# Four graph layers: sampled max pooling, two graph attentions, two-step masked attention

A Trainium2 kernel in raw Bass, and a series of changes to it. Each change is traced through the code, then its result is given.

Each graph passes through a sampled max-pooling layer, two graph-attention layers and a two-step masked attention layer, with a layer normalisation after each. SP loads adjacency and features, Pool gathers neighbour rows by indirect DMA, PE does projections, transposes and attention products into the PSUM buffers `low`, `high`, `side` and `spare`, ACT copies and applies activations, and the vector engine selects neighbours, adds and normalises. Work for the following one or two graphs (adjacency turning, counting, picking) is interleaved with the current graph inside loops that handle two graphs per trip. Cross-engine order comes from `Signal` semaphores whose `at(b, k)` gives the k-th raise of graph b. On the vector engine, `link` and `settle` place drains between dependent instructions.

## The inputs

The reference program's inputs, by name, type and shape:

~~~text
x: float32 [8, 1024, 128]
adj: int32 [8, 1024, 1024]
L0_gnn_W: float32 [256, 128]
L0_gnn_b: float32 [128]
L1_gnn_W: float32 [128, 128]
L1_gnn_b: float32 [128]
L1_gnn_a: float32 [256]
L2_gnn_W: float32 [128, 128]
L2_gnn_a: float32 [256, 1]
L3_gnn_att_W: float32 [128, 128]
L3_gnn_W0: float32 [128, 128]
L3_gnn_b0: float32 [128]
L3_gnn_W1: float32 [128, 128]
L3_gnn_b1: float32 [128]
~~~

## The kernel

This version passes the check below. Parts that the changes do not touch are left out, as marked.

~~~python
import concourse.bass as bass
from concourse import mybir
from contextlib import ExitStack
F32 = mybir.dt.float32
BF16 = mybir.dt.bfloat16
F32R = mybir.dt.float32r
I32 = mybir.dt.int32
U32 = mybir.dt.uint32
ALU = mybir.AluOpType
ACT = mybir.ActivationFunctionType
AX = mybir.AxisListType
P = 128
SAMPLES = 25
NEG_SLOPE = 0.2
EPS = 1e-5
GROUP = 4
PARTS = 3
HALF = 4
RING = 3
LOWEST = -3.0e38
MASKED = 1000.0
GATHERED = 20
GATHERED_FIRST = 13
PICKED = SAMPLES - GATHERED
PICKED_FIRST = SAMPLES - GATHERED_FIRST
X_PARTS = 2
CHUNKS = 2
RSQRT_GUESS = float(0x5f3759df)
class Signal:
    def __init__(self, ctx, nc, name, per, unit=1, ahead=0, first=None):
        self.sem = ctx.enter_context(nc.semaphore(name))
        self.per, self.unit, self.ahead = per, unit, ahead
        self.extra = 0 if first is None else first - per
    def at(self, b, k):
        extra = 0 if isinstance(b, int) and b == 0 else self.extra
        return b * (self.per * self.unit) + (k + self.ahead + extra) * self.unit
    def raised_by(self, instruction):
        return instruction.then_inc(self.sem, self.unit)
class Steps:
    def __init__(self, eng):
        self.settle = eng.drain
    def done(self, instruction):
        pass
    def link(self, instruction):
        self.settle()
FIRST_TILES = 12
FIRST_POOL = {3: 0, 7: 1, 11: 2, 15: 3, 19: 4, 23: 5}
FIRST_LISTS = 16
FIRST_FEEDS = {13: 0, 17: 1}
ATTENTION_PICKS = {2: 4, 4: 5, 6: 6}
FEED_PLACE = {0: 0, 1: 1, 2: 2, 3: 7}
FEED = {0: (1, 2), 1: (1, 3), 2: (2, 0), 3: (2, 1)}
SIDE = {"layer 0": [("keys", 1, 1)],
# ... lines 54 to 61 left out
def gathered_slots(b):
    return GATHERED_FIRST if isinstance(b, int) and b == 0 else GATHERED
def picked_slots(b):
    return SAMPLES - gathered_slots(b)
def tops(b):
    return -(-gathered_slots(b) // 8) * 8
def ring_tiles(i, tiles):
    return len(range(i, tiles, RING))
def exists(b, ahead, graphs, in_loop):
    return in_loop or b + ahead < graphs
def build_graph_layers(nc, x, adj, w0, b0, w1, b1, a1, w2, a2, watt, w3a, b3a, w3b, b3b, out):
    B, N, C = x.shape
    T = N // P
    PAIRS = T // 2
    G = N // GROUP
    GP = P // GROUP
    LOOPED = B - 2
    TOP = tops(1)
# ... lines 80 to 84 left out
    with ExitStack() as ctx:
        def sb(name, shape, dt=F32):
            return ctx.enter_context(nc.sbuf_tensor(name, shape, dt))
        def ps(name, shape, dt=F32):
            return ctx.enter_context(nc.psum_tensor(name, shape, dt))
        def signal(name, per, unit=1, ahead=0, first=None):
            return Signal(ctx, nc, name, per, unit, ahead, first)
# ... lines 92 to 101 left out
        gat_wt0 = sb("gat_wt0", [P, P])
        gat_a = [sb(f"gat_a{l}", [P, 2]) for l in range(2)]
        gat_srow = [sb(f"gat_srow{l}", [P, 2, P]) for l in range(2)]
        b1_row = sb("b1_row", [1, P])
        b1_col = sb("b1_col", [P, 1])
        score_bias = sb("score_bias", [P, 2])
        neg_score_bias = sb("neg_score_bias", [P, 2])
        watt_sb = sb("watt_sb", [P, P])
        w3_sb = [sb(f"w3_sb{l}", [P, P]) for l in range(2)]
        count_through = sb("count_through", [P, P], BF16)
        count_rest = sb("count_rest", [P, P], BF16)
        adj_in = sb("adj_in", [P, 2, N], I32)
        adj_bf = sb("adj_bf", [P, 2, N], BF16)
        adj_less_1 = sb("adj_less_1", [P, 2, N], BF16)
        adj_t = [sb(f"adj_t{i}", [P, T, N], BF16) for i in range(2)]
        degree = [sb(f"degree{i}", [P, T]) for i in range(2)]
        isolated = [sb(f"isolated{i}", [P, T]) for i in range(2)]
        connected = [sb(f"connected{i}", [P, T]) for i in range(2)]
        pool_floor = [sb(f"pool_floor{i}", [P, T]) for i in range(2)]
        keys = sb("keys", [P, 2, G])
        top_keys = sb("top_keys", [P, 2, TOP])
        top_int = sb("top_int", [P, 2, TOP], I32)
        top_base = sb("top_base", [P, 2, TOP], I32)
        top_bit = sb("top_bit", [P, GROUP, 2, TOP], I32)
        members = sb("members", [P, 2, GROUP, TOP])
        top_members = sb("top_members", [P, 2, TOP])
        missing = sb("missing", [P, 2, GATHERED])
        row_base = sb("row_base", [P, 1])
        row_f = sb("row_f", [P, 2, GATHERED])
        rows = sb("rows", [P, T, GATHERED], U32)
        gathered = sb("gathered", [P, RING, GATHERED * C])
        running = [sb(f"running{h}", [P, T, N // 2], BF16) for h in range(2)]
        hot = [sb(f"hot{c}", [P, T // CHUNKS, N // 2], F32R) for c in range(CHUNKS)]
        x_parts = [sb(f"x_part{i}", [P, T, C], F32R) for i in range(X_PARTS)]
# ... lines 136 to 146 left out
        bias_in = work[0:PARTS, 1, P:P + 4 * P].rearrange("p (b a c) -> p b a c", b=4, a=1)
        gat_w = [probs_t[:, 0, 0:P], gat_w1[:, :]]
        gat_wt = [gat_wt0[:, :], probs_t[:, 0, P:2 * P]]
        bias_rest = work[0:PARTS, 2, 0:4 * P].rearrange("p (b a c) -> p b a c", b=4, a=1)
        bias_part = work[0:PARTS, 2, 4 * P:6 * P].bitcast(BF16).rearrange("p (b a c) -> p b a c", b=4, a=1)
        gat_arep = [work[:, 0, l * 2 * P:(l + 1) * 2 * P].rearrange("p (h c) -> p h c", h=2) for l in range(2)]
        b1_rep = work[:, 1, 0:P]
        group_key_i = row_gain[:, 0:G].bitcast(I32)
        values = sb("values", [P, T, C + 1])
        head = xt[:, :].rearrange("p (t c) -> p t c", t=T)
        iso_row = work[0:1, 2, :]
        x_sum = sb("x_sum", [P, 2])
        value_sum = sb("value_sum", [1, C + 1])
        n_nodes = sb("n_nodes", [1, 1])
        top_score = sb("top_score", [P, 2])
        recip_diag = sb("recip_diag", [P, 2, P])
        neg_top = sb("neg_top", [P, 1])
        crest = sb("crest", [P, 1])
        row_shift = sb("row_shift", [P, 1])
# ... lines 166 to 195 left out
        weights = ctx.enter_context(nc.semaphore("weights"))
        consts = ctx.enter_context(nc.semaphore("consts"))
        counting = ctx.enter_context(nc.semaphore("counting"))
        reps_ready = ctx.enter_context(nc.semaphore("reps_ready"))
        setup_psum = ctx.enter_context(nc.semaphore("setup_psum"))
        setup_done = ctx.enter_context(nc.semaphore("setup_done"))
# ... lines 202 to 213 left out
        gathers_begun = ctx.enter_context(nc.semaphore("gathers_begun"))
        loads_begun = ctx.enter_context(nc.semaphore("loads_begun"))
# ... lines 216 to 244 left out
        xw_ready = signal("xw_ready", 4)
        logits_psum = signal("logits_psum", T)
        row_max = signal("row_max", T)
        att_exp = signal("att_exp", T)
        att_turned = signal("att_turned", T)
        att_t_ready = signal("att_t_ready", T)
        diag_ready = signal("diag_ready", T)
        att_heads = signal("att_heads", 4)
        att_tanh = signal("att_tanh", 4, ahead=1)
        block = ctx.enter_context(nc.Block())
        N_CONST = 9 + GROUP
        loads = [(w0_sb[:, :, :], w0.rearrange("(h p) o -> p h o", p=P)),
                 (gat_w[0], w1), (gat_w[1], w2),
                 (gat_a[0][:, :], a1.rearrange("(h p) -> p h", p=P)),
                 (gat_a[1][:, :], a2.rearrange("(h p) a -> p (h a)", p=P)),
                 (b1_row[:, :], b1.rearrange("(a c) -> a c", a=1)),
                 (b1_col[:, :], b1.rearrange("(p a) -> p a", a=1)),
                 (watt_sb[:, :], watt), (w3_sb[0][:, :], w3a), (w3_sb[1][:, :], w3b),
                 ] + [(bias_in[:, i, :, :], bias.rearrange("(a b c) -> a b c", a=1, b=1).to_broadcast([PARTS, 1, P]))
                      for i, bias in enumerate((b0, b1, b3a, b3b))]
        WEIGHTS_IN = 16 * len(loads)
        @block.sync
        def _(sp):
            def load_adj(b, t, freed=None, count=None):
                source = adj_tiles[b, t]
                if freed is not None:
                    sp.wait_ge(freed.sem, count)
                    sp.sem_inc(loads_begun, 1)
                adj_loaded[t % 2].raised_by(sp.dma_start(adj_in[:, t % 2, :], source))
            def load_next(b, t):
                load_adj(b, t, adj_converted, adj_converted.at(b, t - 1))
            def load_x(b, slot):
                if not (isinstance(b, int) and b < 2):
                    sp.wait_ge(out_stored.sem, out_stored.at(b - 1, 0))
                sp.dma_start(xs[slot][:, :, :], x_tiles[b]).then_inc(x_loaded[slot].sem, 16)
# ... lines 280 to 319 left out
        def _(pool):
            nc.gpsimd.memset(ident[:, :], 0.0).then_inc(consts, 1)
            nc.gpsimd.memset(pack_w[:, :], 0.0).then_inc(consts, 1)
            nc.gpsimd.memset(minus_one[:, :], -1.0).then_inc(consts, 1)
            nc.gpsimd.iota(group_key_i, pattern=[[-(1 << GROUP), G]], base=G << GROUP,
                           channel_multiplier=0).then_inc(consts, 1)
            pool.wait_ge(consts, 4)
            nc.gpsimd.affine_select(out=ident[:, :], in_=ident[:, :], compare_op=ALU.not_equal, fill=1.0,
                                    base=0, pattern=[[-1, P]], channel_multiplier=1).then_inc(consts, 1)
            for bit in range(GROUP):
                nc.gpsimd.affine_select(out=pack_w[:, :], in_=pack_w[:, :], compare_op=ALU.not_equal,
                                        fill=float(1 << bit), base=bit, pattern=[[GROUP, GP]],
                                        channel_multiplier=-1).then_inc(consts, 1)
                pool.wait_ge(consts, 6 + bit)
            nc.gpsimd.memset(value_sum[:, C:C + 1], float(N)).then_inc(consts, 1)
            nc.gpsimd.memset(n_nodes[:, :], float(N)).then_inc(consts, 1)
            steps = (count_through, 1), (count_rest, -1)
            for k, (table, step) in enumerate(steps):
                nc.gpsimd.memset(table[:, :], 2.0).then_inc(counting, 1)
            pool.wait_ge(counting, 2)
            for k, (table, step) in enumerate(steps):
                nc.gpsimd.affine_select(out=table[:, :], in_=table[:, :], compare_op=ALU.is_gt, fill=0.0, base=0,
                                        pattern=[[step, P]], channel_multiplier=-step).then_inc(counting, 1)
            pool.wait_ge(counting, 4)
            for k, (table, step) in enumerate(steps):
                nc.gpsimd.affine_select(out=table[:, :], in_=table[:, :], compare_op=ALU.not_equal, fill=1.0, base=0,
                                        pattern=[[step, P]], channel_multiplier=-step).then_inc(consts, 1)
            def gather(b, t):
                if t % 2 == 0:
                    pool.wait_ge(rows_ready.sem, rows_ready.at(b, t // 2 + 1))
                if t >= RING:
                    pool.wait_ge(rows_pooled.sem, rows_pooled.at(b, t - RING + 1))
                elif not (isinstance(b, int) and b == 0):
                    before = max(range(t, T, RING))
                    pool.wait_ge(rows_pooled.sem, rows_pooled.at(b, before + 1 - T))
                pool.sem_inc(gathers_begun, 1)
                for k in range(gathered_slots(b)):
                    rows_gathered[t % RING].raised_by(pool.indirect_dma_start(
                        out=gathered[:, t % RING, k * C:(k + 1) * C], out_offset=None, in_=x_rows,
                        in_offset=bass.IndirectOffsetOnAxis(ap=rows[:, t, k:k + 1], axis=0)))
            for t in range(T):
                gather(0, t)
            with pool.Fori(1, B) as b:
                for t in range(T):
                    gather(b, t)
        @block.scalar
        def _(act):
            def convert(b, slot, pair, graph, place):
                for t in (2 * pair, 2 * pair + 1):
                    act.wait_ge(adj_loaded[t % 2].sem, adj_loaded[t % 2].at(graph, place + 1))
                    adj_converted.raised_by(nc.scalar.activation(
                        adj_bf[:, t % 2, :], adj_in[:, t % 2, :], ACT.Copy,
                        accum_out=degree[slot][:, t:t + 1]))
            def narrow(b, t, place):
                act.wait_ge(adj_loaded[t % 2].sem, adj_loaded[t % 2].at(b, place + t // 2 + 1))
                if t >= 2:
                    act.wait_ge(logits_psum.sem, logits_psum.at(b, t - 1))
                adj_narrowed.raised_by(nc.scalar.activation(
                    adj_less_1[:, t % 2, :], adj_in[:, t % 2, :], ACT.Identity, bias=minus_one[:, 0:1]))
            def take_turned(b, slot, t):
                act.wait_ge(adj_turned.sem, adj_turned.at(b, t + 1))
                adj_t_ready.raised_by(nc.scalar.copy(adj_t[slot][:, :, t * P:(t + 1) * P], turn[:, :, :]))
            def take_count(b, h, j):
                act.wait_ge(count_psum.sem, count_psum.at(b, T * h + j + 1))
                if j == 0 and not (isinstance(b, int) and b == 0):
                    act.wait_ge(hot_ready.sem, hot_ready.at(b, (h - 1) * PICKED * CHUNKS))
                count_taken.raised_by(nc.scalar.copy(running[h][:, j, :], spare[:, :]))
            def feed(b, slot, layer, part, in_loop):
                ahead, pair = FEED[layer]
                if exists(b, ahead, B, in_loop):
                    if part == 0:
                        convert(b + ahead, (slot + ahead) % 2, pair, b, FEED_PLACE[layer])
                    else:
                        for t in (2 * pair, 2 * pair + 1):
                            take_turned(b + ahead, (slot + ahead) % 2, t)
            def take_xt(b, layer):
                if layer == 0 and not (isinstance(b, int) and b == 0):
                    act.wait_ge(x_normed.sem, x_normed.at(b, 0))
                for h in range(2):
                    act.wait_ge(x_turned.sem, x_turned.at(b, 2 * layer + h + 1))
                    xt_ready.raised_by(nc.scalar.activation(xt[:, halves[h]], low[:, halves[h]], ACT.Copy,
                                                            accum_out=x_sum[:, h:h + 1]))
            def norm_half(b, slot, layer):
                act.wait_ge(norm_scale.sem, norm_scale.at(b, layer + 1))
                for t in range(T // 2, T):
                    if layer == 3 and t == T - 1:
                        act.wait_ge(x_normed.sem, x_normed.at(b, 4))
                    last = nc.scalar.activation(xs[slot][:, t, :], xs[slot][:, t, :], ACT.Identity,
                                                scale=rstd[:, t:t + 1], bias=offset[:, t:t + 1])
                x_normed2.raised_by(last)
            def take_xw(b, step, src):
                for h in range(2):
                    tiles = slice(HALF * h, HALF * h + HALF)
                    act.wait_ge(xw_psum.sem, xw_psum.at(b, 2 * step + h + 1))
                    xw_ready.raised_by(nc.scalar.copy(values[:, tiles, 0:C], src[:, tiles, :]))
            def gat(b, slot, layer, in_loop):
# ... lines 416 to 428 left out
                for t in range(T):
                    if t % HALF == 0:
                        act.wait_ge(z_psum.sem, z_psum.at(b, 2 * l + t // HALF + 1))
                    last = nc.scalar.activation(values[:, t, 0:C], high_t[:, t, :], ACT.Copy,
                                                scale=values[:, t, C:C + 1])
# ... lines 434 to 448 left out
            def graph(b, slot, in_loop):
# ... lines 450 to 476 left out
                        att_t_ready.raised_by(nc.scalar.copy(probs_t[:, :, (t - 2) * P:(t - 1) * P], side_t))
                for h in range(2):
                    act.wait_ge(att_heads.sem, att_heads.at(b, h + 1))
                    att_tanh.raised_by(nc.scalar.activation(xt[:, halves[h]], low[:, halves[h]], ACT.Tanh))
                take_xw(b, 1, high_t)
                feed(b, slot, 3, 0, in_loop)
                act.wait_ge(att_tanh.sem, att_tanh.at(b, 2))
                act.wait_ge(xw_ready.sem, xw_ready.at(b, 4))
                for h in range(2):
                    tiles = slice(HALF * h, HALF * h + HALF)
                    act.wait_ge(att_heads.sem, att_heads.at(b, 2 + h + 1))
                    att_tanh.raised_by(nc.scalar.activation(head[:, tiles, :], low_t[:, tiles, :], ACT.Tanh))
                feed(b, slot, 3, 1, in_loop)
                norm_half(b, slot, 3)
                if exists(b, 2, B, in_loop):
                    for j in range(T):
                        take_count(b + 2, 0, j)
            def first_feed(b, pair):
                convert(b, b, pair, 0, b * T // 2 + pair - FIRST_TILES // 2)
                for t in (2 * pair, 2 * pair + 1):
                    take_turned(b, b, t)
# ... lines 498 to 530 left out
        def _(pe):
            def turn_adj(b, slot, t):
                pe.wait_ge(adj_converted.sem, adj_converted.at(b, t + 1))
                if not (isinstance(b, int) and b == 0 and t == 0):
                    pe.wait_ge(adj_t_ready.sem, adj_t_ready.at(b, t))
                for j in range(T):
                    last = nc.tensor.transpose(turn[:, j, :], adj_bf[:, t % 2, j * P:(j + 1) * P], ident_bf[:, :])
                adj_turned.raised_by(last)
            def pack(b, slot, pair):
# ... lines 540 to 547 left out
                packed_ready.raised_by(last)
            def spare_counted(b, h):
                pe.wait_ge(count_taken.sem, count_taken.at(b, T * h + T))
            def spare_maxed(b, q):
                pe.wait_ge(pick_maxed.sem, pick_maxed.at(b, q + 1))
            def spare_turned(b, t):
                pe.wait_ge(adj_t_ready.sem, adj_t_ready.at(b, t + 1))
            def count(b, slot, h, j):
                if j:
                    pe.wait_ge(count_taken.sem, count_taken.at(b, T * h + j))
                    nc.tensor.matmul(spare[:, :], count_rest[:, :], adj_t[slot][:, j - 1, halves[h]], start=False,
                                     stop=False, skip_group_check=True)
                count_psum.raised_by(nc.tensor.matmul(spare[:, :], count_through[:, :], adj_t[slot][:, j, halves[h]],
                                                      start=(j == 0), stop=(j == T - 1), skip_group_check=True))
            def pick(b, q):
                if q == 0:
                    pe.wait_ge(x_split.sem, x_split.at(b, 1))
                per = T // CHUNKS
                for c in range(CHUNKS):
                    pe.wait_ge(hot_ready.sem, hot_ready.at(b, CHUNKS * q + c + 1))
                    for j in range(per):
                        m = per * c + j
                        for part in range(X_PARTS):
                            last = nc.tensor.matmul(spare[:, :], x_parts[part][:, m, :], hot[c][:, j, :],
                                                    start=(m == 0 and part == 0),
                                                    stop=(m == T - 1 and part == X_PARTS - 1))
                    hot_used.raised_by(last)
            def feed_pair(b, slot, pair):
                turn_adj(b, slot, 2 * pair)
                turn_adj(b, slot, 2 * pair + 1)
                pack(b, slot, pair)
            def feed(b, slot, layer, in_loop):
                ahead, pair = FEED[layer]
                if exists(b, ahead, B, in_loop):
                    feed_pair(b + ahead, (slot + ahead) % 2, pair)
            def add_bias(dst, i):
                for h in range(2):
                    nc.tensor.matmul(dst[:, HALF * h:HALF * h + HALF, :], ones_bf[:, :],
                                     bias_parts[:, i, :, :].to_broadcast([PARTS, HALF, P]),
                                     start=True, stop=False, skip_group_check=True)
            def project(dst, w, tiles, biased):
                for t in tiles:
                    last = nc.tensor.matmul(dst[:, t, :], xt[:, t * P:(t + 1) * P], w, start=not biased,
                                            stop=True, skip_group_check=True)
                return last
# ... lines 593 to 665 left out
            def graph(b, slot, in_loop):
                pe.wait_ge(x_loaded[slot].sem, x_loaded[slot].at(b, 2 - slot))
                if not (isinstance(b, int) and b == 0):
                    pe.wait_ge(att_tanh.sem, att_tanh.at(b, 0))
                turn_x(b, slot, 0)
                pe.wait_ge(rows_ready.sem, rows_ready.at(b, PAIRS))
                for t in range(T):
                    last = nc.tensor.transpose(side[0:1, t * P:(t + 1) * P], isolated[slot][:, t:t + 1],
                                               ident[:, :])
                iso_turned.raised_by(last)
                pe.wait_ge(xt_ready.sem, xt_ready.at(b, 2))
                add_bias(low_t, 0)
                project(low_t, w0_sb[:, 0, :], range(T), True)
                for h in range(2):
                    tiles = range(4 * h, 4 * h + 4)
                    pe.wait_ge(rows_pooled.sem, rows_pooled.at(b, 4 * h + 4))
                    for t in tiles:
                        last = nc.tensor.transpose(high[:, t * P:(t + 1) * P], pooled[:, t, :], ident[:, :])
                    pooled_turned.raised_by(last)
                    pe.wait_ge(pooled_t_ready.sem, pooled_t_ready.at(b, h + 1))
                    for t in tiles:
                        last = nc.tensor.matmul(low_t[:, t, :], pooled_t[:, t * P:(t + 1) * P], w0_sb[:, 1, :],
                                                start=False, stop=True, skip_group_check=True)
# ... lines 689 to 697 left out
                    pe.wait_ge(xt_ready.sem, xt_ready.at(b, 6 + h + 1))
                    last = nc.tensor.matmul(high[:, halves[h]], watt_sb[:, :], xt[:, halves[h]], start=True,
                                            stop=True)
                q_psum.raised_by(last)
                add_bias(low_t, 2)
                for h in range(2):
                    xw_psum.raised_by(project(low_t, w3_sb[0][:, :], range(HALF * h, HALF * h + HALF), True))
                pe.wait_ge(q_ready.sem, q_ready.at(b, 1))
                pe.wait_ge(xw_ready.sem, xw_ready.at(b, 2))
                def first_step(h, tiles):
                    for m in tiles:
                        last = nc.tensor.matmul(low[:, halves[h]], values[:, m, 0:C], probs_t[:, m, halves[h]],
                                                start=(m == 0), stop=(m == T - 1))
                    return last
                for t in range(T + 2):
                    if t < T:
                        if t >= 2:
                            pe.wait_ge(att_exp.sem, att_exp.at(b, t - 1))
                        pe.wait_ge(adj_narrowed.sem, adj_narrowed.at(b, t + 1))
                        for half in halves:
                            nc.tensor.matmul((low, high)[t % 2][:, half], queries[:, t * P:(t + 1) * P],
                                             xt[:, half], start=True, stop=False, skip_group_check=True)
                        for half in halves:
                            last = nc.tensor.matmul((low, high)[t % 2][:, half], ident_masked[:, :],
                                                    adj_less_1[:, t % 2, half], start=False, stop=True,
                                                    skip_group_check=True)
                        logits_psum.raised_by(last)
                    if t == T:
                        pe.wait_ge(att_exp.sem, att_exp.at(b, T - 1))
                    if t >= T:
                        first_step(0, range(2 * (t - T), 2 * (t - T) + 2))
                    if t >= 2:
                        pe.wait_ge(diag_ready.sem, diag_ready.at(b, t - 1))
                        if t >= 3:
                            pe.wait_ge(att_t_ready.sem, att_t_ready.at(b, t - 2))
                        for m in range(T):
                            last = nc.tensor.matmul(side_t[:, m, :], work[:, (t - 2) % 3, m * P:(m + 1) * P],
                                                    recip_diag[:, t % 2, :], start=True, stop=True)
                        att_turned.raised_by(last)
                    if t in ATTENTION_PICKS and exists(b, 1, B, in_loop):
                        spare_maxed(b + 1, ATTENTION_PICKS[t] - 1)
                        pick(b + 1, ATTENTION_PICKS[t])
                att_heads.raised_by(first_step(0, range(4, T)))
                pe.wait_ge(att_t_ready.sem, att_t_ready.at(b, T))
                att_heads.raised_by(first_step(1, range(T)))
                if exists(b, 1, B, in_loop):
                    spare_maxed(b + 1, 6)
                    pick(b + 1, 7)
                add_bias(high_t, 3)
                for h in range(2):
                    pe.wait_ge(att_tanh.sem, att_tanh.at(b, h + 1))
                    xw_psum.raised_by(project(high_t, w3_sb[1][:, :], range(HALF * h, HALF * h + HALF), True))
                if exists(b, 1, B, in_loop):
                    spare_maxed(b + 1, 7)
                    pick(b + 1, 8)
                pe.wait_ge(xw_ready.sem, xw_ready.at(b, 4))
                for t in range(T):
                    for m in range(T):
                        last = nc.tensor.matmul(low_t[:, t, :], probs_t[:, m, t * P:(t + 1) * P], values[:, m, 0:C],
                                                start=(m == 0), stop=(m == T - 1))
                    if t % HALF == HALF - 1:
                        att_heads.raised_by(last)
                if exists(b, 1, B, in_loop):
                    spare_maxed(b + 1, 8)
                    feed(b, slot, 3, in_loop)
                    if exists(b, 2, B, in_loop):
                        spare_turned(b + 2, 3)
                    pick(b + 1, 9)
                    if exists(b, 2, B, in_loop):
                        spare_maxed(b + 1, 9)
                        for j in range(T):
                            count(b + 2, slot, 0, j)
            pe.wait_ge(consts, N_CONST)
            pe.wait_ge(setup_done, 1)
            for pair in range(3):
                feed_pair(0, 0, pair)
            pe.wait_ge(weights, WEIGHTS_IN)
            pe.wait_ge(reps_ready, 1)
            for l in range(2):
# ... lines 777 to 786 left out
                                            gat_arep[l][:, h, :], start=True, stop=True)
            last.then_inc(setup_psum, 1)
            pe.wait_ge(setup_done, 3)
            spare_turned(0, 5)
            for j in range(T):
                count(0, 0, 0, j)
            spare_counted(0, 0)
            feed_pair(0, 0, 3)
            spare_turned(0, T - 1)
            for j in range(T):
                count(0, 0, 1, j)
            spare_counted(0, 1)
            for q in range(2 * PICKED_FIRST):
                if q:
                    spare_maxed(0, q - 1)
                pick(0, q)
                if q in FIRST_FEEDS:
                    spare_maxed(0, q)
                    feed_pair(1, 1, FIRST_FEEDS[q])
                    spare_turned(1, 2 * FIRST_FEEDS[q] + 1)
            spare_maxed(0, 2 * PICKED_FIRST - 1)
            for j in range(T):
                count(1, 1, 0, j)
            with pe.Fori(0, LOOPED // 2) as two:
                graph(two * 2, 0, True)
# ... lines 812 to 815 left out
        def _(dve):
            steps = Steps(dve)
            done, settle, link = steps.done, steps.settle, steps.link
            def bc(ap, shape):
                return ap.to_broadcast(shape)
            def top_lists(dst, src, count):
                for k in range(0, count, 8):
                    if k:
# ... lines 824 to 830 left out
            def find_keys(b, slot, pair):
                two = slice(2 * pair, 2 * pair + 2)
                dve.wait_ge(packed_ready.sem, packed_ready.at(b, pair + 1))
                nc.vector.tensor_scalar(isolated[slot][:, two], degree[slot][:, two], 0.0, None, ALU.is_equal)
                nc.vector.tensor_scalar(connected[slot][:, two], degree[slot][:, two], 0.0, None, ALU.is_gt)
# ... lines 836 to 844 left out
            def find_members(b, slot, pair):
# ... lines 846 to 868 left out
                if pair == PAIRS - 1:
                    dve.wait_ge(rows_ready.sem, rows_ready.at(b, PAIRS))
                    link(nc.vector.tensor_scalar(row_base[:, :], row_base[:, :], float(N), None, ALU.add))
            def pool_tile(b, slot, t):
                ring = rows_gathered[t % RING]
                n = gathered_slots(b)
                dve.wait_ge(ring.sem, ring.at(b, (t // RING + 1) * n))
                if t == 0 and not (isinstance(b, int) and b == 0):
                    dve.wait_ge(pooled_turned.sem, pooled_turned.at(b, 0))
                link(nc.vector.tensor_reduce(
                    pooled[:, t, :], gathered[:, t % RING, 0:n * C].rearrange("p (k c) -> p c k", k=n), AX.X, ALU.max))
# ... lines 880 to 882 left out
            def side_work(b, slot, place, in_loop):
                stages = {"keys": find_keys, "members": find_members, "pool": pool_tile}
                for stage, ahead, i in SIDE[place]:
                    if exists(b, ahead, B, in_loop):
                        stages[stage](b + ahead, (slot + ahead) % 2, i)
            def split_x(b, slot):
                dve.wait_ge(x_loaded[slot].sem, x_loaded[slot].at(b, 2 - slot))
                if not (isinstance(b, int) and b == 0):
                    dve.wait_ge(hot_used.sem, hot_used.at(b, 0))
                link(nc.vector.tensor_copy(x_parts[0][:, :, :], xs[slot][:, :, :]))
                x_split.raised_by(nc.vector.tensor_tensor(x_parts[1][:, :, :], xs[slot][:, :, :],
                                                          x_parts[0][:, :, :].bitcast(F32), ALU.subtract))
            def make_hot(b, q):
                h, s = divmod(q, picked_slots(b))
                per = T // CHUNKS
                for c in range(CHUNKS):
                    dve.wait_ge(count_taken.sem, count_taken.at(b, T * h + per * (c + 1)))
                    if q or not (isinstance(b, int) and b == 0):
                        dve.wait_ge(hot_used.sem, hot_used.at(b, CHUNKS * (q - 1) + c + 1))
                    hot_ready.raised_by(nc.vector.tensor_scalar(
                        hot[c][:, :, :], running[h][:, per * c:per * (c + 1), :],
                        float(2 * (gathered_slots(b) + s) + 1), None, ALU.is_equal))
            def max_pick(b, q):
                h, s = divmod(q, picked_slots(b))
                settle()
                dve.wait_ge(hot_used.sem, hot_used.at(b, CHUNKS * (q + 1)))
                if s == 0:
                    pick_maxed.raised_by(nc.vector.tensor_copy(best_t[:, halves[h]], spare[:, :]))
                else:
                    pick_maxed.raised_by(nc.vector.tensor_tensor(best_t[:, halves[h]], best_t[:, halves[h]],
                                                                 spare[:, :], ALU.max))
            def half_stats(slot, h):
                for t in range(HALF * h, HALF * h + HALF):
                    done(nc.vector.bn_stats(stats[:, t, :], xs[slot][:, t, :]))
            def layer_norm(slot):
                settle()
                for t in range(T):
                    done(nc.vector.bn_aggr(moments[:, t, :], stats[:, t, :]))
                settle()
                link(nc.vector.tensor_scalar(spread[:, :], moments[:, :, 1], EPS, None, ALU.add))
                link(nc.vector.tensor_scalar(guess[:, :], spread[:, :].bitcast(I32), 1, None,
                                             ALU.logical_shift_right))
                link(nc.vector.tensor_scalar(rstd[:, :].bitcast(I32), guess[:, :], -1.0, RSQRT_GUESS,
                                             ALU.mult, ALU.add))
                for _ in range(3):
                    link(nc.vector.tensor_tensor(error[:, :], rstd[:, :], rstd[:, :], ALU.mult))
                    link(nc.vector.scalar_tensor_tensor(out=error[:, :], in0=error[:, :], scalar=-0.5,
                                                        in1=spread[:, :], op0=ALU.mult, op1=ALU.mult))
                    link(nc.vector.scalar_tensor_tensor(out=rstd[:, :], in0=error[:, :], scalar=1.5,
                                                        in1=rstd[:, :], op0=ALU.add, op1=ALU.mult))
                norm_scale.raised_by(nc.vector.scalar_tensor_tensor(
                    out=offset[:, :], in0=moments[:, :, 0], scalar=-1.0, in1=rstd[:, :],
                    op0=ALU.mult, op1=ALU.mult))
                for t in range(T // 2):
                    last = nc.vector.tensor_scalar(xs[slot][:, t, :], xs[slot][:, t, :], moments[:, t, 0:1],
                                                   rstd[:, t:t + 1], ALU.subtract, ALU.mult)
                x_normed.raised_by(last)
            def gat(b, slot, layer, in_loop):
# ... lines 941 to 950 left out
                col_row_read.raised_by(nc.vector.tensor_reduce(top_score[:, 1:2], high, AX.X, ALU.max))
                dve.wait_ge(row_psum.sem, row_psum.at(b, layer))
                link(nc.vector.tensor_reduce(top_score[:, 0:1], low, AX.X, ALU.max))
                link(nc.vector.tensor_scalar(neg_top[:, :], top_score[:, 1:2], -1.0, neg_score_bias[:, l:l + 1],
                                             ALU.mult, ALU.add))
                dve.wait_ge(cols_psum.sem, cols_psum.at(b, layer))
                cols = side[:, 0:2 * T].rearrange("p (t h) -> p h t", h=2)
                done(nc.vector.tensor_scalar(col_gap[:, :], cols[:, 1, :], score_bias[:, l:l + 1], neg_top[:, 0:1],
# ... lines 959 to 963 left out
                shifts_ready.raised_by(nc.vector.tensor_scalar(col_shift[:, :], crest[:, :], NEG_SLOPE - 1.0, None,
                                                               ALU.mult))
                dve.wait_ge(row_gain_ready.sem, row_gain_ready.at(b, layer))
                for j in range(T):
                    gat_probs.raised_by(nc.vector.scalar_tensor_tensor(
# ... lines 969 to 974 left out
                for t in range(0, T, 2):
                    dve.wait_ge(gat_heads.sem, gat_heads.at(b, (l * T + t) // 2 + 1))
                    gat_recip.raised_by(nc.vector.reciprocal(recip[:, t:t + 2], heads[:, t:t + 2, C]))
                for h in range(2):
                    tiles = slice(4 * h, 4 * h + 4)
                    dve.wait_ge(elu_ready.sem, elu_ready.at(b, 2 * l + h + 1))
                    link(nc.vector.scalar_tensor_tensor(out=xs[slot][:, tiles, :], in0=relu_part[:, tiles, :],
                                                        scalar=-1.0, in1=xs[slot][:, tiles, :],
# ... lines 983 to 988 left out
            def graph(b, slot, in_loop):
                flat = xs[slot][:, :, :].rearrange("p t c -> p (t c)")
                side_work(b, slot, "layer 0", in_loop)
                for h in range(2):
                    dve.wait_ge(pooled_turned.sem, pooled_turned.at(b, h + 1))
                    pooled_t_ready.raised_by(nc.vector.tensor_tensor(pooled_t[:, halves[h]], high[:, halves[h]],
                                                                     best_t[:, halves[h]], ALU.max))
                for h in range(2):
                    dve.wait_ge(sage_psum.sem, sage_psum.at(b, h + 1))
                    link(nc.vector.scalar_tensor_tensor(out=flat[:, halves[h]], in0=low[:, halves[h]], scalar=0.0,
                                                        in1=flat[:, halves[h]], op0=ALU.max, op1=ALU.add))
# ... lines 1000 to 1008 left out
                for t in range(T + 1):
                    if t < T:
                        dve.wait_ge(logits_psum.sem, logits_psum.at(b, t + 1))
                        row_max.raised_by(nc.vector.tensor_reduce(neg_max[:, t:t + 1], (low, high)[t % 2], AX.X,
                                                                  ALU.max, negate=True))
                    if t >= 1:
                        dve.wait_ge(att_exp.sem, att_exp.at(b, t))
                        link(nc.vector.reciprocal(recip[:, t - 1:t], row_sum[:, t - 1:t]))
                        if t >= 3:
                            dve.wait_ge(att_turned.sem, att_turned.at(b, t - 2))
                        diag_ready.raised_by(nc.vector.tensor_scalar(
                            recip_diag[:, (t + 1) % 2, :], ident[:, :], recip[:, t - 1:t], None, ALU.mult))
# ... lines 1021 to 1023 left out
                side_work(b, slot, "steps", in_loop)
                if picks:
                    max_pick(b + 1, 7)
                    make_hot(b + 1, 8)
                side_work(b, slot, "last step", in_loop)
                if picks:
                    max_pick(b + 1, 8)
                    make_hot(b + 1, 9)
                for h in range(2):
                    dve.wait_ge(att_tanh.sem, att_tanh.at(b, 2 + h + 1))
                    link(nc.vector.tensor_tensor(
                        flat[:, halves[h]], flat[:, halves[h]],
                        head[:, HALF * h:HALF * h + HALF, :].rearrange("p t c -> p (t c)"), ALU.add))
                    half_stats(slot, h)
                layer_norm(slot)
                if picks:
                    max_pick(b + 1, 9)
                side_work(b, slot, "end", in_loop)
            x_normed.raised_by(nc.vector.memset(row_base[:, :], 0.0))
            dve.wait_ge(consts, N_CONST)
            settle()
            dve.wait_ge(setup_done, 1)
            for pair in range(2):
                find_keys(0, 0, pair)
                find_members(0, 0, pair)
            dve.wait_ge(weights, WEIGHTS_IN)
            for l in range(2):
                for h in range(2):
# ... lines 1052 to 1082 left out
            for t in range(len(FIRST_POOL), T):
                pool_tile(0, 0, t)
            dve.wait_ge(setup_done, 3)
            with dve.Fori(0, LOOPED // 2) as two:
                graph(two * 2, 0, True)
# ... lines 1088 to 1090 left out
_INS = ['x', 'adj', 'L0_gnn_W', 'L0_gnn_b', 'L1_gnn_W', 'L1_gnn_b', 'L1_gnn_a', 'L2_gnn_W', 'L2_gnn_a',
        'L3_gnn_att_W', 'L3_gnn_W0', 'L3_gnn_b0', 'L3_gnn_W1', 'L3_gnn_b1']
def kernel(**inputs):
# ... lines 1094 to 1099 left out
    for name in _INS:
        a = _np.ascontiguousarray(inputs[name])
        arrays[f"in_{name}_dram"] = a
        args.append(nc.dram_tensor(f"in_{name}_dram", a.shape, _mybir.dt.from_np(a.dtype), kind="ExternalInput").ap())
    out = nc.dram_tensor("out_0_dram", inputs["x"].shape, _mybir.dt.float32, kind="ExternalOutput").ap()
# ... lines 1105 to 1108 left out
~~~

## The check

Each version is built for the chip and then run in the instruction-level simulator with its race detector on. The run must end, and the outputs must be finite and agree with the reference within bounds. A version can fail by a data race (a PSUM bank conflict among them), a semaphore race, a deadlock, NaN or inf, wrong values, a read of memory that it has not written, or a refusal by the build. The simulator fills memory that was never written with NaN and refuses most reads of bytes that still belong to an earlier tile.

## Change 1, to the kernel above

This one passes the check and is taken as given; a later change starts from it.

~~~diff
--- before.py
+++ after.py
@@ -108,6 +108,7 @@
         neg_score_bias = sb("neg_score_bias", [P, 2])
         watt_sb = sb("watt_sb", [P, P])
         w3_sb = [sb(f"w3_sb{l}", [P, P]) for l in range(2)]
+        pad = sb('pad', [P, 28])
         count_through = sb("count_through", [P, P], BF16)
         count_rest = sb("count_rest", [P, P], BF16)
         adj_in = sb("adj_in", [P, 2, N], I32)
@@ -123,7 +124,7 @@
         top_int = sb("top_int", [P, 2, TOP], I32)
         top_base = sb("top_base", [P, 2, TOP], I32)
         top_bit = sb("top_bit", [P, GROUP, 2, TOP], I32)
-        members = sb("members", [P, 2, GROUP, TOP])
+        members = keys[:, :, 0:GROUP * TOP].rearrange("p i (g k) -> p i g k", g=GROUP)
         top_members = sb("top_members", [P, 2, TOP])
         missing = sb("missing", [P, 2, GATHERED])
         row_base = sb("row_base", [P, 1])
@@ -357,6 +358,7 @@
                     rows_gathered[t % RING].raised_by(pool.indirect_dma_start(
                         out=gathered[:, t % RING, k * C:(k + 1) * C], out_offset=None, in_=x_rows,
                         in_offset=bass.IndirectOffsetOnAxis(ap=rows[:, t, k:k + 1], axis=0)))
+                    pool.drain()
             for t in range(T):
                 gather(0, t)
             with pool.Fori(1, B) as b:
@@ -393,8 +395,6 @@
                         for t in (2 * pair, 2 * pair + 1):
                             take_turned(b + ahead, (slot + ahead) % 2, t)
             def take_xt(b, layer):
-                if layer == 0 and not (isinstance(b, int) and b == 0):
-                    act.wait_ge(x_normed.sem, x_normed.at(b, 0))
                 for h in range(2):
                     act.wait_ge(x_turned.sem, x_turned.at(b, 2 * layer + h + 1))
                     xt_ready.raised_by(nc.scalar.activation(xt[:, halves[h]], low[:, halves[h]], ACT.Copy,
@@ -483,9 +483,8 @@
                 act.wait_ge(att_tanh.sem, att_tanh.at(b, 2))
                 act.wait_ge(xw_ready.sem, xw_ready.at(b, 4))
                 for h in range(2):
-                    tiles = slice(HALF * h, HALF * h + HALF)
                     act.wait_ge(att_heads.sem, att_heads.at(b, 2 + h + 1))
-                    att_tanh.raised_by(nc.scalar.activation(head[:, tiles, :], low_t[:, tiles, :], ACT.Tanh))
+                    att_tanh.raised_by(nc.scalar.activation(xt[:, halves[h]], low[:, halves[h]], ACT.Tanh))
                 feed(b, slot, 3, 1, in_loop)
                 norm_half(b, slot, 3)
                 if exists(b, 2, B, in_loop):
~~~

## Change 2, on top of change 1

~~~diff
--- before.py
+++ after.py
@@ -108,7 +108,6 @@
         neg_score_bias = sb("neg_score_bias", [P, 2])
         watt_sb = sb("watt_sb", [P, P])
         w3_sb = [sb(f"w3_sb{l}", [P, P]) for l in range(2)]
-        pad = sb('pad', [P, 28])
         count_through = sb("count_through", [P, P], BF16)
         count_rest = sb("count_rest", [P, P], BF16)
         adj_in = sb("adj_in", [P, 2, N], I32)
@@ -124,7 +123,7 @@
         top_int = sb("top_int", [P, 2, TOP], I32)
         top_base = sb("top_base", [P, 2, TOP], I32)
         top_bit = sb("top_bit", [P, GROUP, 2, TOP], I32)
-        members = keys[:, :, 0:GROUP * TOP].rearrange("p i (g k) -> p i g k", g=GROUP)
+        members = sb("members", [P, 2, GROUP, TOP])
         top_members = sb("top_members", [P, 2, TOP])
         missing = sb("missing", [P, 2, GATHERED])
         row_base = sb("row_base", [P, 1])
@@ -154,7 +153,6 @@
         b1_rep = work[:, 1, 0:P]
         group_key_i = row_gain[:, 0:G].bitcast(I32)
         values = sb("values", [P, T, C + 1])
-        head = xt[:, :].rearrange("p (t c) -> p t c", t=T)
         iso_row = work[0:1, 2, :]
         x_sum = sb("x_sum", [P, 2])
         value_sum = sb("value_sum", [1, C + 1])
@@ -252,6 +250,8 @@
         diag_ready = signal("diag_ready", T)
         att_heads = signal("att_heads", 4)
         att_tanh = signal("att_tanh", 4, ahead=1)
+        head_turned = signal("head_turned", 2)
+        head_added = signal("head_added", 2)
         block = ctx.enter_context(nc.Block())
         N_CONST = 9 + GROUP
         loads = [(w0_sb[:, :, :], w0.rearrange("(h p) o -> p h o", p=P)),
@@ -358,7 +358,6 @@
                     rows_gathered[t % RING].raised_by(pool.indirect_dma_start(
                         out=gathered[:, t % RING, k * C:(k + 1) * C], out_offset=None, in_=x_rows,
                         in_offset=bass.IndirectOffsetOnAxis(ap=rows[:, t, k:k + 1], axis=0)))
-                    pool.drain()
             for t in range(T):
                 gather(0, t)
             with pool.Fori(1, B) as b:
@@ -675,6 +674,8 @@
                 pe.wait_ge(xt_ready.sem, xt_ready.at(b, 2))
                 add_bias(low_t, 0)
                 project(low_t, w0_sb[:, 0, :], range(T), True)
+                if not (isinstance(b, int) and b == 0):
+                    pe.wait_ge(head_added.sem, head_added.at(b, 0))
                 for h in range(2):
                     tiles = range(4 * h, 4 * h + 4)
                     pe.wait_ge(rows_pooled.sem, rows_pooled.at(b, 4 * h + 4))
@@ -703,7 +704,7 @@
                     xw_psum.raised_by(project(low_t, w3_sb[0][:, :], range(HALF * h, HALF * h + HALF), True))
                 pe.wait_ge(q_ready.sem, q_ready.at(b, 1))
                 pe.wait_ge(xw_ready.sem, xw_ready.at(b, 2))
-                def first_step(h, tiles):
+                def attend(h, tiles):
                     for m in tiles:
                         last = nc.tensor.matmul(low[:, halves[h]], values[:, m, 0:C], probs_t[:, m, halves[h]],
                                                 start=(m == 0), stop=(m == T - 1))
@@ -724,7 +725,7 @@
                     if t == T:
                         pe.wait_ge(att_exp.sem, att_exp.at(b, T - 1))
                     if t >= T:
-                        first_step(0, range(2 * (t - T), 2 * (t - T) + 2))
+                        attend(0, range(2 * (t - T), 2 * (t - T) + 2))
                     if t >= 2:
                         pe.wait_ge(diag_ready.sem, diag_ready.at(b, t - 1))
                         if t >= 3:
@@ -736,9 +737,9 @@
                     if t in ATTENTION_PICKS and exists(b, 1, B, in_loop):
                         spare_maxed(b + 1, ATTENTION_PICKS[t] - 1)
                         pick(b + 1, ATTENTION_PICKS[t])
-                att_heads.raised_by(first_step(0, range(4, T)))
+                att_heads.raised_by(attend(0, range(4, T)))
                 pe.wait_ge(att_t_ready.sem, att_t_ready.at(b, T))
-                att_heads.raised_by(first_step(1, range(T)))
+                att_heads.raised_by(attend(1, range(T)))
                 if exists(b, 1, B, in_loop):
                     spare_maxed(b + 1, 6)
                     pick(b + 1, 7)
@@ -750,12 +751,13 @@
                     spare_maxed(b + 1, 7)
                     pick(b + 1, 8)
                 pe.wait_ge(xw_ready.sem, xw_ready.at(b, 4))
-                for t in range(T):
-                    for m in range(T):
-                        last = nc.tensor.matmul(low_t[:, t, :], probs_t[:, m, t * P:(t + 1) * P], values[:, m, 0:C],
-                                                start=(m == 0), stop=(m == T - 1))
-                    if t % HALF == HALF - 1:
-                        att_heads.raised_by(last)
+                for h in range(2):
+                    att_heads.raised_by(attend(h, range(T)))
+                for h in range(2):
+                    pe.wait_ge(att_tanh.sem, att_tanh.at(b, 2 + h + 1))
+                    for t in range(HALF * h, HALF * h + HALF):
+                        last = nc.tensor.transpose(high[:, t * P:(t + 1) * P], xt[:, t * P:(t + 1) * P], ident[:, :])
+                    head_turned.raised_by(last)
                 if exists(b, 1, B, in_loop):
                     spare_maxed(b + 1, 8)
                     feed(b, slot, 3, in_loop)
@@ -1029,10 +1031,9 @@
                     max_pick(b + 1, 8)
                     make_hot(b + 1, 9)
                 for h in range(2):
-                    dve.wait_ge(att_tanh.sem, att_tanh.at(b, 2 + h + 1))
-                    link(nc.vector.tensor_tensor(
-                        flat[:, halves[h]], flat[:, halves[h]],
-                        head[:, HALF * h:HALF * h + HALF, :].rearrange("p t c -> p (t c)"), ALU.add))
+                    dve.wait_ge(head_turned.sem, head_turned.at(b, h + 1))
+                    link(head_added.raised_by(nc.vector.tensor_tensor(
+                        flat[:, halves[h]], flat[:, halves[h]], high[:, halves[h]], ALU.add)))
                     half_stats(slot, h)
                 layer_norm(slot)
                 if picks:
~~~

The change computes the second attention step transposed into low, turns its tanh back through high with new signals head_turned and head_added, and undoes the members view, pad and drain. Two things are to be checked: whether every rewrite of high waits for its last reader, and whether xt is not overwritten until projections and transposes have read it, given that take_xt has no x_normed wait.

`project(high_t, w3_sb[1][:, :], ...)` fills `high`, and the ACT copies of `take_xw(b, 1, high_t)` read it. PE passes `xw_ready.at(b, 4)` before the second step's `attend`, so its later transposes into `high` follow both copies. Their readers are the two vector additions, each behind `head_turned.at(b, h + 1)` and each raising `head_added`. With two raises per graph, `head_added.at(b, 0)` is `2 * b`: both additions of the preceding graph are over before the pooled transposes write `high`.

The second tanh writes `xt` behind the third and fourth `att_heads`, which PE raises after both projections that read `xt`. The Trainium skill's page "TensorE: Matmul & The Clock Gate" states that matmuls complete in program order, so those reads are over. The transposes wait for the matching `att_tanh`, and the next `turn_x` stands behind them, so `x_turned` in `take_xt` covers their reads.

ACT reaches that tanh after `convert`, which waits on `adj_loaded`; `take_turned` comes later, so PE's new wait closes no circle. `members` is again a tensor and `pad` is gone, which restores the kernel's SBUF allocations.

Verdict: it passes the check.

Result: the version passed the check.

## Change 3, on top of change 2

~~~diff
--- before.py
+++ after.py
@@ -674,8 +674,6 @@
                 pe.wait_ge(xt_ready.sem, xt_ready.at(b, 2))
                 add_bias(low_t, 0)
                 project(low_t, w0_sb[:, 0, :], range(T), True)
-                if not (isinstance(b, int) and b == 0):
-                    pe.wait_ge(head_added.sem, head_added.at(b, 0))
                 for h in range(2):
                     tiles = range(4 * h, 4 * h + 4)
                     pe.wait_ge(rows_pooled.sem, rows_pooled.at(b, 4 * h + 4))
~~~

The change removes the tensor engine's wait on head_added before a graph's pooled transposes write high. Two things are to be checked: whether the wait on xt_ready, through norm_half and norm_scale, places the previous graph's vector reads of high before those transposes, and whether no earlier instruction in the next graph writes high ahead of that ordering.

The two `tensor_tensor` additions read `high[:, halves[h]]`, and `link` puts a drain after each. `layer_norm(slot)` follows and raises `norm_scale` from a later vector instruction. On ACT, `norm_half(b, slot, 3)` waits for `norm_scale.at(b, 4)`, and the next graph's `take_xt` comes later on that queue, which the Trainium skill's page "PSUM — Partial Sum Buffer" calls strict FIFO. Its two layer-0 copies raise `xt_ready`, and PE waits for `xt_ready.at(b, 2)` before the loop over `pooled`. The chain addition, drain, `norm_scale`, ACT copy, `xt_ready`, transpose therefore covers both halves of `high`.

At the start of the next graph, `turn_x(b, slot, 0)` delivers what `take_xt` reads from `low`. The `isolated` transposes write `side[0:1, ...]`, and `add_bias(low_t, 0)` with its `project` writes `low_t`. The write to `high` is the transpose of `pooled[:, t, :]`, issued behind the `xt_ready` wait.

`head_added` is still raised twice per graph, and dropping a wait on it adds no dependence that could close a circle.

Verdict: it passes the check.

Result: the version passed the check.

## Change 4, to the kernel above

~~~diff
--- before.py
+++ after.py
@@ -393,8 +393,6 @@
                         for t in (2 * pair, 2 * pair + 1):
                             take_turned(b + ahead, (slot + ahead) % 2, t)
             def take_xt(b, layer):
-                if layer == 0 and not (isinstance(b, int) and b == 0):
-                    act.wait_ge(x_normed.sem, x_normed.at(b, 0))
                 for h in range(2):
                     act.wait_ge(x_turned.sem, x_turned.at(b, 2 * layer + h + 1))
                     xt_ready.raised_by(nc.scalar.activation(xt[:, halves[h]], low[:, halves[h]], ACT.Copy,
~~~

The change removes the x_normed wait that take_xt performed at layer 0 of every graph. Two things are to be checked: whether norm_half's wait on norm_scale places the vector engine's reads of head before the next graph's writes to xt, and whether x_turned places the tensor engine's earlier reads of xt before those writes.

`head` is a view of `xt`, and the vector engine reads it in two additions, each behind `att_tanh.at(b, 2 + h + 1)` and each followed by the drain in `link`. `layer_norm(slot)` then raises `norm_scale`. ACT waits for `norm_scale.at(b, 4)` in `norm_half(b, slot, 3)`, and before its last tile also for `x_normed.at(b, 4)`. The next graph's `take_xt` stands later on the same queue, so both reads of `head` have finished before it writes `xt`. The same chain covers ACT's own tanh writes to those bytes, since each addition waited for them.

PE reads `xt` in the `watt_sb` product, in the logits and in both `project` calls of the attention layer. All are issued before the next graph's `turn_x(b, slot, 0)`. The Trainium skill's page "TensorE: Matmul & The Clock Gate" states that matmuls start and complete in program order. `take_xt` still waits for `x_turned.at(b, 2 * layer + h + 1)`, counts 1 and 2 at layer 0, before each half. Those counts come from the transposes behind the old reads, so the writes find `xt` free.

Verdict: it passes the check.

Result: the version passed the check.
